# A change to a kernel

A Trainium2 kernel in raw Bass. Each change is traced through the code before it is run; then its result is given, and at the end why.

## The inputs

From the reference program:

~~~python
kernel_name = 'mk_decoder_preln_d4_seqx_r8_3357f6'
~~~

The reference program's inputs, by name, type and shape:

~~~text
x: float32 [8, 128, 128]
ctx_1024: float32 [8, 128, 128]
mask_BxSxS2_bf0: bool [8, 128, 128]
L0_attn_Wq: float32 [128, 1024]
L0_attn_Wkv: float32 [128, 64]
L0_attn_null_kv: float32 [64]
L0_attn_Wout: float32 [1024, 128]
L0_xattn_Wk: float32 [128, 128]
L0_xattn_bk: float32 [128]
L0_xattn_Wq: float32 [128, 128]
L0_xattn_bq: float32 [128]
L0_xattn_Wv: float32 [128, 128]
L0_xattn_bv: float32 [128]
L0_xattn_W1: float32 [128, 512]
L0_xattn_b1: float32 [512]
L0_xattn_W2: float32 [512, 128]
L0_xattn_b2: float32 [128]
L0_ffn_w_gate: float32 [512, 128]
L0_ffn_w_up: float32 [512, 128]
L0_ffn_w_down: float32 [128, 512]
L1_attn_in_proj_w: float32 [644, 128]
L1_attn_conv_w: float32 [384, 4]
L1_attn_conv_b: float32 [384]
L1_attn_init_states: float32 [4, 64, 64]
L1_attn_dt_bias: float32 [4]
L1_attn_A_log: float32 [4]
L1_attn_D: float32 [4]
L1_attn_norm_w: float32 [256]
L1_attn_out_proj_w: float32 [128, 256]
L1_xattn_wq_w: float32 [128, 128]
L1_xattn_wq_b: float32 [128]
L1_xattn_wk_w: float32 [128, 128]
L1_xattn_wk_b: float32 [128]
L1_xattn_wv_w: float32 [128, 128]
L1_xattn_wv_b: float32 [128]
L1_xattn_wo_w: float32 [128, 128]
L1_xattn_wo_b: float32 [128]
L1_ffn_router_scale: float32 [128]
L1_ffn_router_w: float32 [128, 8]
L1_ffn_gating_w: float32 [8, 2, 256, 128]
L1_ffn_linear_w: float32 [8, 256, 128]
L1_ffn_per_expert_scale: float32 [8]
L2_attn_Wq: float32 [128, 768]
L2_attn_Wk: float32 [128, 768]
L2_attn_Wv: float32 [128, 1536]
L2_attn_Wg: float32 [128, 1536]
L2_attn_Wo: float32 [1536, 128]
L2_attn_conv_q: float32 [768, 4]
L2_attn_conv_k: float32 [768, 4]
L2_attn_conv_v: float32 [1536, 4]
L2_attn_Wgk: float32 [128, 12]
L2_attn_Wb: float32 [128, 12]
L2_attn_b_b: float32 [12]
L2_attn_A_log: float32 [12]
L2_attn_dt_bias: float32 [12]
L2_attn_g_norm_weight: float32 [128]
L2_xattn_w_q: float32 [128, 128]
L2_xattn_b_q: float32 [128]
L2_xattn_w_k: float32 [128, 128]
L2_xattn_b_k: float32 [128]
L2_xattn_w_v: float32 [128, 128]
L2_xattn_b_v: float32 [128]
L2_xattn_w_o: float32 [128, 128]
L2_xattn_b_o: float32 [128]
L2_ffn_router_w: float32 [64, 128]
L2_ffn_correction_bias: float32 [64]
L2_ffn_up_w: float32 [64, 128, 64]
L2_ffn_down_w: float32 [64, 64, 128]
L2_ffn_shared_up_w: float32 [128, 256]
L2_ffn_shared_down_w: float32 [256, 128]
L3_attn_w_r: float32 [128, 128]
L3_attn_w_k: float32 [128, 128]
L3_attn_w_v: float32 [128, 128]
L3_attn_w_g: float32 [128, 128]
L3_attn_w_o: float32 [128, 128]
L3_attn_time_maa_k: float32 [128]
L3_attn_time_maa_v: float32 [128]
L3_attn_time_maa_r: float32 [128]
L3_attn_time_maa_g: float32 [128]
L3_attn_time_decay: float32 [16]
L3_attn_time_faaaa: float32 [16]
L3_attn_ln_g: float32 [128]
L3_attn_ln_b: float32 [128]
L3_xattn_Wq: float32 [128, 128]
L3_xattn_Wk: float32 [128, 128]
L3_xattn_Wv: float32 [128, 128]
L3_xattn_Wo: float32 [128, 128]
L3_ffn_W1: float32 [8, 128, 512]
L3_ffn_b1: float32 [8, 512]
L3_ffn_W2: float32 [8, 512, 128]
L3_ffn_b2: float32 [8, 128]
L3_ffn_Wr: float32 [128, 8]
L3_ffn_br: float32 [8]
~~~

## The kernel

This version passes the check below. Parts that the changes do not touch are left out, as marked.

~~~python
import numpy as np
import concourse.bass as bass
from concourse import mybir
F32 = mybir.dt.float32
BF16 = mybir.dt.bfloat16
U8 = mybir.dt.uint8
ALU = mybir.AluOpType
ACT = mybir.ActivationFunctionType
X = mybir.AxisListType.X
B, T, D = 8, 128, 128
H, HD = 16, 8
TOK = B * T
HALF = 512
# ... lines 14 to 21 left out
def pipeline(engine, step, per, lag, units=None):
# ... lines 23 to 55 left out
def bc(ap, axis, n):
    a = ap.unsqueeze(axis)
    shape = list(a.shape)
    shape[axis] = n
    return a.to_broadcast(shape)
def rows_of(ap, n):
    return ap.rearrange("p (a b) -> p a b", a=n)
def layer_norm(nc, g, st, loads, awaited):
    norm = Norm(nc, g, st, name="first_")
    with nc.Block() as block:
# ... lines 66 to 83 left out
        def _(act):
            for half in range(2):
                norm.keep(act, half, g.bank[half])
# ... lines 87 to 91 left out
def turn_context(nc, g, loads):
    with Stage(nc, "context") as st:
        ctx = st.sb("ctx", [T, B, D])
        loaded, turned = st.sem("loaded"), st.sem("turned")
        with nc.Block() as block:
# ... lines 97 to 113 left out
            def _(act):
                for half in range(2):
                    act.wait_ge(turned, half + 1)
                    nc.scalar.activation(g.ctxT[:, half * HALF:(half + 1) * HALF], g.bank[half][:], ACT.Copy)
            @block.vector
            def _(dve):
# ... lines 120 to 124 left out
                nc.vector.tensor_reduce(g.in_group[:], g.const["head"].rearrange("p (i r) -> p r i", r=4), X, ALU.add)
# ... lines 126 to 132 left out
class Norm:
    def __init__(self, nc, g, st, ahead=False, name="norm_"):
        self.nc, self.g = nc, g
        name = "ahead_" if ahead else name
        (self.var_ready, self.rstd_ready, self.h_ready, self.turned, self.hT_kept) = (
            st.sem(name + s) for s in ("var_ready", "rstd_ready", "h_ready", "turned", "hT_kept"))
        self.stats, self.moments, self.var, self.rstd, self.power = g.norm_scratch
        self.rooted, self.scaled, self.kept = 0, 0, 0
        if not ahead:
# ... lines 142 to 147 stand in the diff
            return
        for n in range(4 * half, 4 * half + 4):
            nc.vector.bn_stats(self.stats[:, n, :], g.x[:, n, :])
        dve.drain()
        for n in range(4 * half, 4 * half + 4):
            nc.vector.bn_aggr(self.moments[:, n, :], self.stats[:, n, :])
        dve.drain()
        b = slice(4 * half, 4 * half + 4)
        nc.vector.tensor_scalar(self.var[:, b], self.moments[:, b, 1], eps, None, ALU.add).then_inc(self.var_ready, 1)
    def invert(self, pool, half):
        if half < self.rooted:
            return
        b = slice(4 * half, 4 * half + 4)
        pool.wait_ge(self.var_ready, half + 1 - self.rooted)
        self.nc.gpsimd.tensor_tensor(self.rstd[:, b], self.var[:, b], self.power[:, b], ALU.pow).then_inc(self.rstd_ready, 1)
    def scale(self, dve, half):
        nc, g = self.nc, self.g
        if half < self.scaled:
            return
        if half >= self.rooted:
            dve.wait_ge(self.rstd_ready, half + 1 - self.rooted)
        for n in range(4 * half, 4 * half + 4):
            nc.vector.tensor_scalar(g.h[:, n, :], g.x[:, n, :], self.moments[:, n, 0:1], self.rstd[:, n:n + 1],
                                    ALU.subtract, ALU.mult).then_inc(self.h_ready, 1)
    def turn(self, pe, half, bank):
        if half < self.kept:
            return
        for j in range(4):
            if half >= self.scaled:
                pe.wait_ge(self.h_ready, 4 * (half - self.scaled) + j + 1)
            last = self.nc.tensor.transpose(bank[:, j * T:(j + 1) * T], self.g.h[:, 4 * half + j, :], self.g.ident)
        last.then_inc(self.turned, 1)
    def await_turned(self, engine, half):
        if half >= self.kept:
            engine.wait_ge(self.turned, half + 1 - self.kept)
    def keep(self, act, half, bank):
        if half < self.kept:
            return
        self.await_turned(act, half)
        self.nc.scalar.activation(self.g.hT[:, half * HALF:(half + 1) * HALF], bank[:], ACT.Copy).then_inc(self.hT_kept, 1)
    def await_kept(self, engine, half):
        if half >= self.kept:
            engine.wait_ge(self.hT_kept, half + 1 - self.kept)
def multi_query_attention(nc, g, w, st):
    NH, DH, Q = 16, 64, 4
    UNITS = B * NH // Q
    SCALE = DH ** -0.5
    W = T + 2
    norm, ahead = Norm(nc, g, st), Norm(nc, g, st, ahead=True)
    qT, kvT, kv = st.sb("qT", [128, NH // 2, TOK]), st.sb("kvT", [128, B, W]), st.sb("kv", [T, B, DH])
    causal, null_wide = st.sb("causal", [T, W], BF16), st.sb("null_wide", [128, T])
    top, shift, sums, inv = (st.sb(s, [T, 4, Q]) for s in ("top", "shift", "sums", "inv"))
    p, pT, oT = st.sb("p", [T, 4, Q, W]), st.sb("pT", [T, 3, Q * T]), st.sb("oT", [128, 4, 2 * T])
    (made, kept_act, kept_dve, null_ready, null_done, scored, shifted, exped, inverted, normed, turned, pT_kept_act,
     pT_kept_dve, mixed, oT_kept, projected, added) = (
        st.sem(s) for s in ("made", "kept_act", "kept_dve", "null_ready", "null_done", "scored", "shifted", "exped",
                            "inverted", "normed", "turned", "pT_kept_act", "pT_kept_dve", "mixed", "oT_kept",
                            "projected", "added"))
    bank = g.bank
# ... lines 207 to 223 left out
        j, half = (Q0.index(i), 0) if i in Q0 else (Q1.index(i), 1)
# ... lines 225 to 230 left out
    with nc.Block() as block:
# ... lines 232 to 235 left out
        def _(pool):
# ... lines 237 to 245 left out
            for m in range(UNITS):
                pool.wait_ge(inverted, m + 1)
                nc.gpsimd.tensor_tensor(p[:, m % 4, :, 0:T], p[:, m % 4, :, 0:T], bc(inv[:, m % 4, :], 2, T),
                                        ALU.mult).then_inc(normed, 1)
# ... lines 250 to 252 left out
        def _(pe):
            def make(i, lhsT, half):
                if i >= 4:
                    await_kept(pe, i - 4)
                nc.tensor.matmul(part(i)[:], lhsT, g.hT[:, half * HALF:(half + 1) * HALF], start=True, stop=True).then_inc(made, 1)
            def make_queries(i):
                j, half = (Q0.index(i), 0) if i in Q0 else (Q1.index(i), 1)
                make(i, w["wq"][:, j * 128:(j + 1) * 128], half)
            def make_values(i, half):
                await_kept(pe, i - 4)
                for j in range(4):
                    b = 4 * half + j
                    last = nc.tensor.matmul(part(i)[:, j * DH:(j + 1) * DH], g.hT[:, b * T:(b + 1) * T],
                                            w["wkv2"][:, 0:DH], start=True, stop=True)
                last.then_inc(made, 1)
            def scores(s):
# ... lines 269 to 279 left out
                if s >= 3:
                    pe.wait_ge(exped, s - 2)
# ... lines 282 to 290 left out
                last.then_inc(scored, 1)
            def turn(m):
                pe.wait_ge(normed, m + 1)
                if m >= 1:
                    await_pT(pe, m - 1)
                for i in range(Q):
                    last = nc.tensor.transpose(tps[:, i * T:(i + 1) * T], p[:, m % 4, i, 0:T], g.ident)
                last.then_inc(turned, 1)
            def mix(m):
                await_pT(pe, m)
                if m >= 1:
                    pe.wait_ge(oT_kept, m)
                if m >= 3:
                    pe.wait_ge(added, (m - 1) // 2)
# ... lines 305 to 308 left out
            def project(h):
                pe.wait_ge(oT_kept, min(2 * h + 3, UNITS))
                if h >= 1:
                    pe.wait_ge(added, h)
                for m in (2 * h, 2 * h + 1):
                    for j in range(2):
                        pair = 2 * (m % 4) + j
                        last = nc.tensor.matmul(out_bank, oT[:, m % 4, j * T:(j + 1) * T],
                                                w["wout"][:, pair * D:(pair + 1) * D],
                                                start=(m % 2 == 0 and j == 0), stop=(m % 2 == 1 and j == 1))
                last.then_inc(projected, 1)
# ... lines 320 to 344 left out
            for s in range(2, UNITS + 6):
# ... lines 346 to 353 left out
                if s == 32:
                    pe.wait_ge(exped, 30)
                    ahead.turn(pe, 0, bank[4])
        @block.scalar
        def _(act):
            def keep_hT(half):
                act.wait_ge(norm.turned, half + 1)
                nc.scalar.activation(g.hT[:, half * HALF:(half + 1) * HALF], part(3 * half)[:], ACT.Copy).then_inc(kept_act, 1)
            def keep_queries(i):
                act.wait_ge(made, MADE.index(i) + 1)
                nc.scalar.activation(queries(i), part(i)[:], ACT.Copy).then_inc(kept_act, 1)
            def weigh(s):
# ... lines 366 to 369 left out
                for a in range(2):
                    for j in range(2):
                        i = 2 * a + j
                        last = nc.scalar.activation(p[:, s % 4, i, 0:T + 1], bank[k + a][:, j * W:j * W + T + 1], ACT.Exp,
                                                    bias=shift[:, s % 4, i:i + 1], scale=SCALE,
                                                    accum_out=sums[:, s % 4, i:i + 1])
                last.then_inc(exped, 1)
# ... lines 377 to 401 left out
        def _(dve):
            def keep_keys(i, half):
                dve.wait_ge(made, MADE.index(i) + 1)
                nc.vector.tensor_copy(keys(half), rows_of(part(i)[:], 4)).then_inc(kept_dve, 1)
            def keep_queries(i):
                dve.wait_ge(made, MADE.index(i) + 1)
                nc.vector.tensor_copy(queries(i), part(i)[:]).then_inc(kept_dve, 1)
            def keep_values(i, half):
                dve.wait_ge(made, MADE.index(i) + 1)
                nc.vector.tensor_tensor(kv[:, 4 * half:4 * half + 4, :], rows_of(part(i)[:, 0:4 * DH], 4),
                                        bc(w["null_row"][:, 0:DH], 1, 4), ALU.subtract).then_inc(kept_dve, 1)
            def find_shift(s):
                dve.wait_ge(scored, s + 1)
                nc.vector.tensor_reduce(top[:, s % 4, :].rearrange("p (a j) -> p a j", a=2), both_banks(s), X, ALU.max)
                dve.drain()
                nc.vector.tensor_scalar(shift[:, s % 4, :], top[:, s % 4, :], -SCALE, None, ALU.mult).then_inc(shifted, 1)
            def invert(m):
                dve.wait_ge(exped, m + 1)
                nc.vector.reciprocal(inv[:, m % 4, :], sums[:, m % 4, :]).then_inc(inverted, 1)
# ... lines 421 to 425 left out
            def keep_mixed(m):
# ... lines 427 to 429 left out
                nc.vector.tensor_copy(oT[:, m % 4, :], oT_bank).then_inc(oT_kept, 1)
            def add(h):
                dve.wait_ge(projected, h + 1)
                nc.vector.tensor_tensor(g.x[:, h // 2, :], g.x[:, h // 2, :], out_bank, ALU.add).then_inc(added, 1)
            norm.take_moments(dve, 0)
            norm.take_moments(dve, 1)
            norm.scale(dve, 0)
            norm.scale(dve, 1)
            keep_keys(KV0, 0)
# ... lines 439 to 441 left out
            keep_queries(Q0[1])
            keep_queries(Q0[3])
            keep_values(VAL0, 0)
            find_shift(0)
            keep_queries(Q0[5])
            keep_queries(Q0[7])
            find_shift(1)
            invert(0)
            keep_keys(KV1, 1)
            keep_queries(Q1[1])
            keep_queries(Q1[3])
            invert(1)
            keep_queries(Q1[5])
            keep_queries(Q1[7])
            keep_values(VAL1, 1)
            for s in range(2, UNITS + 6):
# ... lines 458 to 463 left out
                if 2 <= s - 1 < UNITS:
                    invert(s - 1)
                if 0 <= s - 4 < UNITS:
                    keep_mixed(s - 4)
                if s == 24:
                    dve.drain()
                    ahead.take_moments(dve, 0)
                if s == 29:
                    dve.wait_ge(norm.turned, 2)
# ... lines 473 to 480 stand in the diff
    ks, values = st.sb("ks", [128, 4, TOK]), st.sb("values", [T, B, H, 4 * HD])
    shift, kT, minus = st.sb("shift", [128, 4]), st.sb("kT", [128, HALF]), st.sb("minus", [128, 4, T])
    slots = values[:].rearrange("p b (j s) (t d) -> p (b j) (s t) d", s=2, d=HD)[:, :, 0::5, :]
    counters = values[:].rearrange("p b (j s) d -> p (b j) (s d)", s=2)[:, :, 2 * HD::4 * HD + 1]
    qT, oT = st.sb("qT", [128, TOK]), st.sb("oT", [128, TOK])
# ... lines 486 to 503 stand in the diff
        return t[:, half * HALF:(half + 1) * HALF]
    with nc.Block() as block:
        @block.sync
        def _(sp):
            start_loads(sp, st.loads, [])
        @block.gpsimd
        def _(pool):
            if mask_source is not None:
                pool.wait_ge(g.mask_loaded, 16)
# ... lines 513 to 526 stand in the diff
            nc.gpsimd.memset(counters[:, 32:64, :], 1.0).then_inc(cleared, 1)
            pool.wait_ge(kT_kept, 1)
            nc.gpsimd.tensor_tensor(ks[:, :, HALF:TOK], bc(kT[:], 1, 4), bc(g.in_group[:], 2, HALF),
                                    ALU.mult).then_inc(k_kept_too, 1)
            if last_bias:
                pool.wait_ge(norm.h_ready, 4 * (2 - norm.scaled))
                nc.gpsimd.tensor_tensor(g.x[:], g.x[:], bc(w["bo"], 1, B), ALU.add).then_inc(biased, 1)
            if carries:
# ... lines 535 to 542 stand in the diff
                    b = 4 * half + j
                    last = nc.tensor.matmul(v_bank[half][:, j * D:(j + 1) * D], g.ctxT[:, b * T:(b + 1) * T], w["wv"],
                                            start=False, stop=True, skip_group_check=True)
# ... lines 546 to 557 stand in the diff
                if n >= 1:
                    pe.wait_ge(topT_kept, n)
                if n >= 3:
                    pe.wait_ge(raw_kept, n - 2)
                if n >= 4:
                    pe.wait_ge(oT_kept, n - 3)
                if mask is not None:
                    if n == 0 and mask_source is not None:
                        pe.wait_ge(mask_ready, 1)
                    for i in range(G):
                        nc.tensor.matmul(score[i][:], g.ident_bf[:], bc(mask(n), 1, 4), start=True, stop=False)
                for i in range(G):
                    rows = slice(32 * i, 32 * i + 32)
                    nc.tensor.matmul(score[i][:], qT[rows, n * T:(n + 1) * T], ks[rows, :, n * T:(n + 1) * T],
                                     start=mask is None, stop=True).then_inc(scored, 1)
            def flip_scores(n):
# ... lines 574 to 586 stand in the diff
                                         skip_group_check=True)
                for r in range(4):
                    for i in range(G):
                        rows = slice(32 * i, 32 * i + 32)
                        nc.tensor.matmul(flip[i][:, r * T:(r + 1) * T], ks[rows, r, n * T:(n + 1) * T],
                                         qT[rows, n * T:(n + 1) * T], start=(mask is None and r == 0), stop=False,
                                         skip_group_check=True)
                for r in range(4):
                    for i in range(G):
                        rows = slice(32 * i, 32 * i + 32)
                        last = nc.tensor.matmul(flip[i][:, r * T:(r + 1) * T], minus[rows, r, :], topT[rows, :],
# ... lines 598 to 600 left out
            def mix_values(n):
                pe.wait_ge(exped, G * (n + 1))
# ... lines 603 to 607 left out
                            h = 8 * R + 2 * j + s
                            last = nc.tensor.matmul(mix[32 * j:32 * j + 32, R * T:(R + 1) * T], values[:, n, h, :],
                                                    pT[:, n % 2, h, :], start=(s == 0), stop=(s == 1))
                last.then_inc(mixed, 1)
            def turn_out(n):
# ... lines 613 to 626 stand in the diff
                if n + 1 < B:
                    pe.wait_ge(exped, G * (n + 1) + 1)
                for R in range(2):
                    last = nc.tensor.transpose(turned_bank[:, R * T:(R + 1) * T], raw[:, R, :], g.ident)
                last.then_inc(turned, 1)
# ... lines 632 to 653 stand in the diff
                    scores(k)
                if 0 <= k - 1 < B:
# ... lines 656 to 679 stand in the diff
            def keep_values(half):
                act.wait_ge(cleared, half + 1)
                act.wait_ge(v_made, half + 1)
                nc.scalar.activation(slots[:, 32 * half:32 * half + 32], v_bank[half][:].rearrange("p (m s d) -> p m s d", s=2, d=HD),
                                     ACT.Copy).then_inc(v_kept, 1)
            def weigh(n, banks):
                if n >= 2:
                    act.wait_ge(mixed, n - 1)
                for i in banks:
                    act.wait_ge(flipped, G * n + i + 1)
                    nc.scalar.activation(pT[:, n % 2, 4 * i:4 * i + 4, :], rows_of(flip[i][:], 4), ACT.Exp,
                                         scale=scale).then_inc(exped, 1)
            def keep_out(n):
                act.wait_ge(o_turned, n + 1)
                nc.scalar.activation(oT[:, n * T:(n + 1) * T], o_bank, ACT.Copy).then_inc(oT_kept, 1)
            def keep_raw(n):
                act.wait_ge(mixed, n + 1)
# ... lines 697 to 728 stand in the diff
                for i in range(G):
                    dve.wait_ge(scored, G * n + i + 1)
                    nc.vector.tensor_reduce(top[:, 32 * i:32 * i + 32:HD], rows_of(score[i][:], 4), X,
                                            ALU.max).then_inc(topped, 1)
# ... lines 733 to 735 left out
            def normalise(n):
# ... lines 737 to 740 left out
                nc.vector.tensor_tensor(o[:], heads[:, :, 0:2 * HD].rearrange("p m (s d) -> p m s d", s=2),
                                        bc(inv[:], 3, HD), ALU.mult).then_inc(normed, 1)
            def add(n):
                if n == 0 and last_bias:
# ... lines 745 to 769 stand in the diff
def cross_attention(nc, g, w, st):
    small_head_attention(nc, g, w, st, HD ** -0.5, g.ctxT, out_weight=w["wo"])
def masked_cross_attention(nc, g, w, st):
    mask = st.sb("mask", [T, B, T], BF16)
    small_head_attention(nc, g, w, st, HD ** -0.5, g.ctxT, lambda n: mask[:, n, :], (mask, g.mask8), out_weight=w["wo"])
def attention_with_mlp(nc, g, w, st):
    NJ = 4
    bank = g.bank
    oT, hid = small_head_attention(nc, g, w, st, 1.0, g.hT, lambda n: g.shifted_bf[:, 0, :])
    up, kept, down = st.sem("up"), st.sem("kept"), st.sem("down")
    ahead = Norm(nc, g, st, ahead=True)
    ternary = TernaryWeights(nc, g, st)
    with nc.Block() as block:
        @block.gpsimd
        def _(pool):
            ahead.invert(pool, 0)
        @block.tensor
        def _(pe):
            for m in range(2 * NJ):
                j, half = m % NJ, m // NJ
                if m >= 6:
                    pe.wait_ge(kept, m - 5)
                if m == 5:
                    ternary.average(pe, bank[7])
                nc.tensor.matmul(bank[m % 6][:], w["w1"][:, j * 128:(j + 1) * 128],
                                 oT[:, half * HALF:(half + 1) * HALF], start=True, stop=True).then_inc(up, 1)
            for b in range(B):
                if b % 4 == 0:
                    pe.wait_ge(kept, NJ * (b // 4 + 1))
# ... lines 799 to 807 left out
        def _(act):
            for m in range(2 * NJ):
                j, half = m % NJ, m // NJ
                act.wait_ge(up, m + 1)
                nc.scalar.activation(hid[:, j, half * HALF:(half + 1) * HALF], bank[m % 6][:], ACT.Gelu,
                                     bias=w["b1"][:, j:j + 1]).then_inc(kept, 1)
        @block.vector
        def _(dve):
            def add(half):
                b = slice(4 * half, 4 * half + 4)
                dve.wait_ge(down, half + 1)
                nc.vector.tensor_tensor(g.x[:, b, :], g.x[:, b, :], rows_of(bank[6 + half][:], 4), ALU.add)
# ... lines 820 to 825 left out
            ahead.take_moments(dve, 0)
            add(1)
    g.norm_rooted = 1
class TernaryWeights:
# ... lines 830 to 834 left out
    def sum_rows(self, dve):
# ... lines 836 to 840 left out
        nc.vector.tensor_scalar(rowsum[:], rowsum[:], 1.0 / (HALF * D), None, ALU.mult).then_inc(self.summed, 1)
# ... lines 842 to 857 left out
class SoftmaxRouter:
    E = 8
    def __init__(self, nc, g, w, st):
        self.nc, self.g, self.w = nc, g, w
        E = self.E
        self.combine = st.sb("combine", [T, B, E])
        self.logit, self.best, self.keep = st.sb("logit", [T, B, E]), st.sb("best", [T, B, 8]), st.sb("keep", [T, B, E])
        self.total, self.combT = st.sb("total", [T, B]), st.sb("combT", [E, TOK])
        self.made, self.centered, self.exped, self.routed, self.combine_turned, self.combT_kept, self.biases = (
            st.sem(s) for s in ("made", "centered", "exped", "routed", "combine_turned", "combT_kept", "biases"))
# ... lines 868 to 889 left out
    def scalar(self, act):
        act.wait_ge(self.centered, 1)
        self.nc.scalar.activation(self.logit[:], self.logit[:], ACT.Exp).then_inc(self.exped, 1)
    def keep_weights(self, act):
        act.wait_ge(self.combine_turned, 1)
        for half in range(2):
# ... lines 896 to 898 left out
    def vector(self, dve):
        nc, g, w, E = self.nc, self.g, self.w, self.E
        logit, best, keep, total = self.logit, self.best, self.keep, self.total
# ... lines 902 to 911 left out
        dve.wait_ge(self.exped, 1)
# ... lines 913 to 918 left out
        nc.vector.tensor_tensor(self.combine[:], keep[:], bc(total[:], 2, E), ALU.mult).then_inc(self.routed, 1)
    def add_biases(self, dve):
        dve.wait_ge(self.biases, 1)
        for half in range(2):
            b = slice(4 * half, 4 * half + 4)
            self.nc.vector.tensor_tensor(self.g.x[:, b, :], self.g.x[:, b, :], rows_of(self.g.bank[6 + half][:], 4), ALU.add)
class RenormedRouter:
    E = 8
    def __init__(self, nc, g, w, st):
        self.nc, self.g, self.w = nc, g, w
        E = self.E
# ... lines 930 to 932 left out
        self.logit, self.best, self.keep = st.sb("logit", [T, B, E]), st.sb("best", [T, B, 8]), st.sb("keep", [T, B, E])
        self.total, self.fix = st.sb("total", [T, B]), st.sb("fix", [T, B])
        self.power_set, self.squared, self.rms_ready, self.router_ready, self.made, self.centered, self.exped = (
            st.sem(s) for s in ("power_set", "squared", "rms_ready", "router_ready", "made", "centered", "exped"))
# ... lines 937 to 949 left out
    def scalar(self, act):
        act.wait_ge(self.centered, 1)
        self.nc.scalar.activation(self.logit[:], self.logit[:], ACT.Exp).then_inc(self.exped, 1)
# ... lines 953 to 963 left out
    def vector(self, dve):
        nc, g, w, E = self.nc, self.g, self.w, self.E
        logit, best, keep, total, fix = self.logit, self.best, self.keep, self.total, self.fix
# ... lines 967 to 977 left out
        dve.wait_ge(self.exped, 1)
# ... lines 979 to 991 left out
class GroupedRouter:
    E, G, SCALE = 64, 8, 2.5
    def __init__(self, nc, g, w, st):
        self.nc, self.g, self.w = nc, g, w
        E, G = self.E, self.G
        self.combine = st.sb("combine", [T, B, E])
        self.score, self.biased, self.chosen, self.rest = (st.sb(s, [T, B, E]) for s in ("score", "biased", "chosen", "rest"))
# ... lines 999 to 1019 left out
    def score_groups(self, dve, half):
        nc, G = self.nc, self.G
        score, biased, chosen, rest = (self.of(t, half) for t in (self.score, self.biased, self.chosen, self.rest))
# ... lines 1023 to 1038 left out
        nc, G = self.nc, self.G
# ... lines 1040 to 1055 left out
    def choose_experts(self, dve, half):
        nc = self.nc
        biased, rest, best = (self.of(t, half) for t in (self.biased, self.rest, self.best))
# ... lines 1059 to 1064 left out
    def weigh_experts(self, dve, half):
        nc = self.nc
        score, chosen, rest, combine = (self.of(t, half) for t in (self.score, self.chosen, self.rest, self.combine))
# ... lines 1068 to 1081 left out
def many_experts(nc, g, w, st):
    SHARED, TILES, AHEAD, BATCH, RING = 2, 32, 20, 4, 3
    PER_HALF = SHARED + TILES
    UNITS = 2 * PER_HALF
    norm, route = Norm(nc, g, st), GroupedRouter(nc, g, w, st)
    bank = g.bank
# ... lines 1088 to 1098 left out
        half, j = k // PER_HALF, k % PER_HALF
        return half, j < SHARED, (TILES + j if j < SHARED else j - SHARED)
    def weighed_before(k):
        half, j = k // PER_HALF, k % PER_HALF
# ... lines 1103 to 1250 left out
def gated_experts(nc, g, w, st):
    E, TILES = 8, 2
    norm, route = Norm(nc, g, st), RenormedRouter(nc, g, w, st)
    bank = g.bank
    act_out, aT = st.sb("act_out", [128, 2, TILES, HALF]), st.sb("aT", [128, 2, TILES, HALF])
    hidden, activated, gated, summed, added = (st.sem(s) for s in ("hidden", "activated", "gated", "summed", "added"))
# ... lines 1257 to 1260 left out
    with nc.Block() as block:
# ... lines 1262 to 1270 left out
        def _(pe):
# ... lines 1272 to 1280 left out
            def project_down(m):
                half, ex, u = unit(m)
                pe.wait_ge(gated, TILES * (m + 1))
                if m >= 2:
                    pe.wait_ge(added, m - 1)
# ... lines 1286 to 1317 left out
        def _(dve):
# ... lines 1319 to 1327 left out
            def weigh(m):
# ... lines 1329 to 1336 left out
                last.then_inc(added, 1)
# ... lines 1338 to 1348 left out
def wide_experts(nc, g, w, st):
    E, TILES = 8, 4
    norm, route = Norm(nc, g, st), SoftmaxRouter(nc, g, w, st)
    bank = g.bank
    rows, shift = st.sb("rows", [E * TILES, 128]), st.sb("shift", [128, E * TILES])
    aT = st.sb("aT", [128, 2, TILES, HALF])
    rows_loaded, rows_turned, shift_kept, hidden, activated, summed, added = (
# ... lines 1356 to 1361 left out
    with nc.Block() as block:
# ... lines 1363 to 1409 left out
        def _(act):
# ... lines 1411 to 1415 left out
            for m in range(UNITS):
# ... lines 1417 to 1421 left out
                for j in range(TILES):
                    act.wait_ge(hidden, TILES * m + j + 1)
                    nc.scalar.activation(aT[:, u, j, :], up[j][:], ACT.Gelu,
                                         bias=shift[:, TILES * ex + j:TILES * ex + j + 1]).then_inc(activated, 1)
# ... lines 1426 to 1449 left out
def ternary_ffn(nc, g, w, st):
    INNER, PAIRS = HALF, B // 2
    bank, wq, unit = g.bank, g.ternary_wq, g.ternary_unit
    norm, ahead = Norm(nc, g, st), Norm(nc, g, st, ahead=True)
# ... lines 1454 to 1460 left out
    quantised, h_turned, hqT_kept, hidden, silu_ready, prod_ready, inverted, scaled, rounded, prod_turned, prodT_kept, made, added = (
# ... lines 1462 to 1464 left out
    with nc.Block() as block:
# ... lines 1466 to 1474 left out
        def _(pe):
# ... lines 1476 to 1501 left out
            def project(q):
                for u in range(2):
                    pe.wait_ge(prodT_kept, 2 * q + u + 1)
                    if q >= 1:
                        pe.wait_ge(added, 2 * q + u - 1)
                    for j in range(4):
                        last = nc.tensor.matmul(out[u][:, 0:D], prodT[:, u, j, :], wq[:, 2, j * D:(j + 1) * D],
                                                start=(j == 0), stop=(j == 3))
                    last.then_inc(made, 1)
# ... lines 1511 to 1531 left out
            def scale(q):
                act.wait_ge(inverted, q + 1)
                if q >= 1:
                    act.wait_ge(rounded, q)
                for u in range(2):
                    n = 2 * q + u
                    last = nc.scalar.activation(prodf[:, u, :], prod[:, q % 2, u, :], ACT.Copy, scale=inv2[:, n:n + 1])
                last.then_inc(scaled, 1)
# ... lines 1540 to 1593 left out
            def add(q):
                for n in (2 * q, 2 * q + 1):
                    dve.wait_ge(made, n + 1)
                    nc.vector.scalar_tensor_tensor(g.x[:, n, :], out[n % 2][:, 0:D], out_scale[:, n:n + 1], g.x[:, n, :],
                                                   ALU.mult, ALU.add).then_inc(added, 1)
# ... lines 1599 to 1620 left out
def time_mix(nc, g, w, st):
    bank = g.bank
    QUARTERS, PAIR, GROUP = B // 2, 2 * T, 4
    norm, ahead = Norm(nc, g, st), Norm(nc, g, st, ahead=True)
    hTp = st.sb("hTp", [D, B, T + 1])
    one_minus = st.sb("one_minus", [D, 4])
    own, earlier = st.sb("own", [D, 4, D]), st.sb("earlier", [D, 4, D])
    kT, gateT = st.sb("kT", [D, TOK]), st.sb("gateT", [D, TOK])
# ... lines 1629 to 1643 left out
     var_ready, rstd_ready, rstd_turned, rstdT_kept, spread, scaled, gated, made, added) = (st.sem(x) for x in names)
    R, K, V, G = range(4)
    turn_bank, r_bank, k_bank, v_bank, g_bank = bank[0:2], (bank[2], bank[7]), (bank[3], bank[6]), (bank[4], bank[7]), bank[6:8]
    score, y_bank, c_bank, small_bank, last_bank = bank[0:4], bank[4], bank[5], bank[6], (bank[7], *bank[0:3])
# ... lines 1648 to 1653 left out
    with nc.Block() as block:
# ... lines 1655 to 1687 left out
        def _(pe):
# ... lines 1689 to 1754 left out
            def project(q):
                pe.wait_ge(gated, q + 1)
                for i in range(2):
                    last = nc.tensor.matmul(last_bank[q][:, PAIR + i * D:PAIR + (i + 1) * D], z[:, q % 2, i * T:(i + 1) * T], w["w_o"],
                                            start=True, stop=True)
                last.then_inc(made, 1)
# ... lines 1761 to 1813 left out
        def _(act):
# ... lines 1815 to 1829 left out
            def keep_values(half):
                act.wait_ge(cleared, half + 1)
                act.wait_ge(v_made, half + 1)
                nc.scalar.activation(slots[:, 4 * half:4 * half + 4].rearrange("p b j s d -> p (b j) s d"),
                                     v_bank[half][:].rearrange("p (m s d) -> p m s d", s=4, d=HD), ACT.Copy).then_inc(v_kept, 1)
# ... lines 1835 to 1927 left out
            def scale(q):
                dve.wait_ge(spread, q + 1)
                if q >= 2:
                    dve.wait_ge(made, q - 1)
                nc.vector.scalar_tensor_tensor(z[:, q % 2, :], last_bank[q][:, 0:PAIR], ln_cols[:, 0:1], cT[:, q % 2, :],
                                               ALU.mult, ALU.mult).then_inc(scaled, 1)
                dve.drain()
                dve.wait_ge(g_kept, q // 2 + 1)
                nc.vector.scalar_tensor_tensor(z[:, q % 2, :], z[:, q % 2, :], ln_cols[:, 1:2], gateT[:, q * PAIR:(q + 1) * PAIR],
                                               ALU.add, ALU.mult).then_inc(gated, 1)
            def add(q):
                dve.wait_ge(made, q + 1)
                b = slice(2 * q, 2 * q + 2)
                nc.vector.tensor_tensor(g.x[:, b, :], g.x[:, b, :], rows_of(last_bank[q][:, PAIR:2 * PAIR], 2),
                                        ALU.add).then_inc(added, 1)
# ... lines 1943 to 1976 left out
    g.norm_scaled, g.norm_kept = 1, 0
# ... lines 1978 to 1989 left out
def state_space(nc, g, w, st):
    norm = Norm(nc, g, st)
    NH, DH, DS, TAPS = 4, 64, 64, 4
    DI = NH * DH
    bank = g.bank
# ... lines 1995 to 2102 left out
    staged, exponents, prods, decay_ready, pairs, summed, y_made, rms_ready, y_ready, y_turned, yT_kept, made, added = (
# ... lines 2104 to 2229 left out
def delta_rule(nc, g, w, st):
    norm, ahead = Norm(nc, g, st), Norm(nc, g, st, ahead=True)
    NH, DK, DV, TAPS, G, NB = 12, 64, 128, 4, 4, 32
    GROUPS = NH // G
    ORDER = (2, 3, 0, 1, 4, 5, 6, 7)
    FIRST = (2, 3, 4, 0, 1, 5, 6, 7)
    bank, banks = g.bank, g.banks
    TILES = [M for M in range(8 * GROUPS) if M < 8 or M % 8 < 4]
# ... lines 2238 to 2282 left out
     var_ready, rstd_ready, gated, o_turned, yT_kept, out_made, added) = (st.sem(x) for x in names)
# ... lines 2284 to 2330 left out
    with nc.Block() as block:
# ... lines 2332 to 2387 left out
                last = nc.gpsimd.tensor_copy(pick[:, i, 2 * i:2 * i + 2], g.const["half"])
# ... lines 2389 to 2416 left out
        def _(pe):
            def project(M):
                hg, m = M // 8, M % 8
                if M == 0:
                    norm.await_kept(pe, 0)
                if hg == 0:
                    if m >= 3:
                        tile_read(pe, M - 3)
                elif m < 2:
                    pe.wait_ge(p_ready, B * hg)
                else:
                    tile_read(pe, M - 2)
                for half in range(2):
                    if M == 0 and half == 1:
                        norm.await_kept(pe, 1)
                    last = nc.tensor.matmul(bank[pair_at(M) + half], weights_of(M)[0], g.hT[:, half * HALF:(half + 1) * HALF],
                                            start=True, stop=True)
                last.then_inc(proj, 1)
# ... lines 2435 to 3067 left out
    g.norm_scaled, g.norm_kept = 1, 1
# ... lines 3069 to 3079 left out
    g.banks = nc.alloc_psum_tensor("banks", [128, 8, HALF], F32)
    g.bank = [g.banks[:, n, :] for n in range(8)]
# ... lines 3082 to 3087 left out
    g.in_group, g.ones_slots = sb("in_group", [128, 4], F32), sb("ones_slots", [T, 4, 32], F32)
# ... lines 3089 to 3094 left out
    g.norm_rooted, g.norm_scaled, g.norm_kept = 0, 0, 0
# ... lines 3096 to 3106 left out
        elif name in ("L2_attn", "L3_ffn"):
            tile = g.region_b[:, 0:cols]
        elif name in first_b:
            at = sum(layouts[n][1] for n in first_b[:first_b.index(name)])
            tile = g.region_b[:, at:at + cols]
        elif name in last_c:
            at = sum(layouts[n][1] for n in last_c[:last_c.index(name)])
            tile = g.region_c[:, at:at + cols]
        elif name in first_c:
# ... lines 3116 to 3187 left out
def attention_pieces(weights, biases=None):
# ... lines 3189 to 3192 left out
    bq, bk, bv, bo = biases
    return pieces + [("bq", column(bq)), ("bk", column(bk)), ("bv", every_row(bv)), ("bo", every_row(bo))]
def state_space_pieces(i):
    w_in, conv_w, conv_b = i["L1_attn_in_proj_w"], i["L1_attn_conv_w"], i["L1_attn_conv_b"]
    parts = ((0, 128), (128, 256), (256, 320), (320, 384))
    taps, shift = np.zeros((128, 4, 4), np.float32), np.zeros((128, 4), np.float32)
# ... lines 3199 to 3272 left out
~~~

## The check

Each version is built for the chip and then run in the instruction-level simulator with its race detector on. The run must end, and the outputs must be finite and agree with the reference within bounds. A version can fail by a data race, a semaphore race, a deadlock, NaN or inf, wrong values, a read of memory that it has not written, or a refusal by the build. The simulator fills memory that was never written with NaN and refuses most reads of bytes that still belong to an earlier tile.

## Change 1, to the kernel above

~~~diff
--- before.py
+++ after.py
@@ -142,6 +142,9 @@
             self.scaled, self.kept = g.norm_scaled, g.norm_kept
             self.rooted = max(g.norm_rooted, self.scaled)
             g.norm_rooted, g.norm_scaled, g.norm_kept = 0, 0, 0
+    @staticmethod
+    def is_kept(g):
+        return g.norm_kept == 1
     def take_moments(self, dve, half, eps=1e-5):
         nc, g = self.nc, self.g
         if half < self.rooted:
@@ -473,8 +476,10 @@
                     ahead.scale(dve, 0)
     g.norm_scaled, g.norm_kept = 1, 1
 def small_head_attention(nc, g, w, st, scale, keys_from, mask=None, mask_source=None, out_weight=None):
-    LAST = B + 3
+    LAST = B + 4
     G = 4
+    split = Norm.is_kept(g)
+    FIRST = HALF // 2 if split else HALF
     carries = out_weight is not None
     norm = Norm(nc, g, st)
     ahead = Norm(nc, g, st, ahead=True) if carries else None
@@ -486,18 +491,19 @@
     top, topT = st.sb("top", [T, 128]), st.sb("topT", [128, T])
     pT, raw = st.sb("pT", [T, 2, H, T]), st.sb("raw", [128, 2, T])
     inv, o = st.sb("inv", [T, H // 2, 2]), st.sb("o", [T, H // 2, 2, HD])
-    (cleared, shift_ready, minus_ready, mask_ready, q_made, q_kept, k_made, k_kept, k_kept_too,
+    (cleared, shift_ready, minus_ready, mask_ready, q_made, q_kept, k_made, k_made_too, k_kept, k_kept_by_dve, k_kept_too,
      kT_kept, v_made, v_kept, biased, scored, topped, top_turned, topT_kept, flipped, exped, mixed, raw_kept, turned,
      normed, o_turned, oT_kept, projected, added) = (
         st.sem(s) for s in ("cleared", "shift_ready", "minus_ready", "mask_ready", "q_made",
-                            "q_kept", "k_made", "k_kept", "k_kept_too", "kT_kept", "v_made", "v_kept", "biased", "scored",
+                            "q_kept", "k_made", "k_made_too", "k_kept", "k_kept_by_dve", "k_kept_too", "kT_kept", "v_made", "v_kept", "biased", "scored",
                             "topped", "top_turned", "topT_kept", "flipped", "exped", "mixed", "raw_kept", "turned",
                             "normed", "o_turned", "oT_kept", "projected", "added"))
     bank = g.bank
     score, flip = bank[0:4], bank[4:8]
+    k_bank_too = bank[3]
     mix, o_bank, top_bank = bank[0], bank[1][:, 0:T], bank[3][:, 0:T]
     turned_bank, out_bank = bank[4], bank[5][:, 0:D]
-    hT_bank, q_bank, k_bank, v_bank = (bank[0], bank[4]), (bank[2], bank[5]), (bank[1], bank[6]), (bank[3], bank[7])
+    hT_bank, q_bank, k_bank, v_bank = (bank[0], bank[4]), (bank[2], bank[7]), (bank[1], bank[6]), (bank[7], bank[5])
     keys_here = keys_from is g.hT
     last_bias = "bo" in w.places and out_weight is not None
     def half_of(t, half):
@@ -513,14 +519,14 @@
                 nc.gpsimd.tensor_scalar(mask_source[0][:], mask_source[1][:], NEG, None, ALU.mult).then_inc(mask_ready, 1)
             pool.wait_ge(w.loaded, 16)
             nc.gpsimd.tensor_tensor(shift[:], g.in_group[:], w["bk"].to_broadcast([128, 4]), ALU.mult).then_inc(shift_ready, 1)
+            norm.invert(pool, 0)
+            nc.gpsimd.memset(top[:], 0.0)
+            nc.gpsimd.tensor_scalar(minus[:], bc(g.in_group[:], 2, T), -1.0, None, ALU.mult).then_inc(minus_ready, 1)
+            norm.invert(pool, 1)
             for b in range(4):
                 nc.gpsimd.memset(values[:, b, :, :], 0.0)
-            nc.gpsimd.memset(top[:], 0.0)
-            nc.gpsimd.tensor_scalar(minus[:], bc(g.in_group[:], 2, T), -1.0, None, ALU.mult).then_inc(minus_ready, 1)
             pool.drain()
             nc.gpsimd.memset(counters[:, 0:32, :], 1.0).then_inc(cleared, 1)
-            norm.invert(pool, 0)
-            norm.invert(pool, 1)
             for b in range(4, B):
                 nc.gpsimd.memset(values[:, b, :, :], 0.0)
             pool.drain()
@@ -535,8 +541,13 @@
                 ahead.invert(pool, 0)
         @block.tensor
         def _(pe):
-            def make_keys(half):
-                nc.tensor.matmul(k_bank[half][:], w["wk"], half_of(keys_from, half), start=True, stop=True).then_inc(k_made, 1)
+            def make_first_keys():
+                nc.tensor.matmul(k_bank[0][:, 0:FIRST], w["wk"], keys_from[:, 0:FIRST], start=True, stop=True).then_inc(k_made, 1)
+                if split:
+                    nc.tensor.matmul(k_bank_too[:, 0:HALF - FIRST], w["wk"], keys_from[:, FIRST:HALF],
+                                     start=True, stop=True).then_inc(k_made_too, 1)
+            def make_more_keys():
+                nc.tensor.matmul(k_bank[1][:], w["wk"], half_of(keys_from, 1), start=True, stop=True).then_inc(k_made, 1)
             def make_values(half):
                 nc.tensor.matmul(v_bank[half][:], g.ident, bc(w["bv"], 1, 4), start=True, stop=False, skip_group_check=True)
                 for j in range(4):
@@ -546,12 +557,15 @@
                 last.then_inc(v_made, 1)
             def make_queries(half):
                 norm.await_kept(pe, half)
+                if half == 1:
+                    pe.wait_ge(v_kept, 1)
                 nc.tensor.matmul(q_bank[half][:], w["wq"], half_of(g.hT, half), start=True, stop=True).then_inc(q_made, 1)
             def scores(n):
                 if n == 0:
                     pe.wait_ge(q_kept, 1)
                     pe.wait_ge(k_kept, 4)
-                    pe.wait_ge(v_kept, 1)
+                if n == 0 and split:
+                    pe.wait_ge(k_kept_by_dve, 4)
                 if n == 4:
                     pe.wait_ge(q_kept, 2)
                     pe.wait_ge(k_kept_too, 1)
@@ -574,13 +588,15 @@
                 pe.wait_ge(topT_kept, n + 1)
                 if n == 0:
                     pe.wait_ge(v_kept, 2)
+                    pe.wait_ge(kT_kept, 1)
+                    pe.wait_ge(q_kept, 2)
                     pe.wait_ge(minus_ready, 1)
                 if n >= 1:
                     pe.wait_ge(exped, G * n)
                 if n >= 2:
                     pe.wait_ge(normed, n - 1)
-                if n >= 3 and out_weight is not None:
-                    pe.wait_ge(added, n - 2)
+                if n >= 4 and out_weight is not None:
+                    pe.wait_ge(added, n - 3)
                 if mask is not None:
                     for i in range(G):
                         nc.tensor.matmul(flip[i][:], mask(n), bc(g.ident_bf[:], 1, 4), start=True, stop=False,
@@ -613,14 +629,16 @@
                 pe.wait_ge(normed, n + 1)
                 if n + 3 < B:
                     pe.wait_ge(topped, G * (n + 3) + 2)
+                if n >= 1:
+                    pe.wait_ge(oT_kept, n)
                 nc.tensor.transpose(o_bank, o[:].rearrange("p m s d -> p (m s d)"), g.ident).then_inc(o_turned, 1)
             def turn_top(n):
                 pe.wait_ge(topped, G * (n + 1))
                 nc.tensor.transpose(top_bank, top[:], g.ident).then_inc(top_turned, 1)
             def project(n):
                 pe.wait_ge(oT_kept, n + 1)
-                if n + 2 < B:
-                    pe.wait_ge(exped, G * (n + 2) + 2)
+                if n + 3 < B:
+                    pe.wait_ge(exped, G * (n + 3) + 2)
                 nc.tensor.matmul(out_bank, oT[:, n * T:(n + 1) * T], out_weight, start=True, stop=True).then_inc(projected, 1)
             def turn_mixed(n):
                 pe.wait_ge(raw_kept, n + 1)
@@ -632,22 +650,25 @@
             pe.wait_ge(w.loaded, 16)
             if norm.kept:
                 make_queries(0)
+                make_first_keys()
+            elif keys_here:
+                norm.turn(pe, 0, hT_bank[0])
+                make_queries(0)
+                make_first_keys()
+            else:
+                make_first_keys()
+            make_values(0)
             if not keys_here:
-                make_keys(0)
-            if norm.scaled and not norm.kept:
+                make_more_keys()
+            make_values(1)
+            if not norm.kept and not keys_here:
                 norm.turn(pe, 0, hT_bank[0])
-            make_values(0)
-            if not norm.scaled:
-                norm.turn(pe, 0, hT_bank[0])
-            if not norm.kept:
                 make_queries(0)
-            if keys_here:
-                make_keys(0)
             scores(0)
             norm.turn(pe, 1, hT_bank[1])
             make_queries(1)
-            make_keys(1)
-            make_values(1)
+            if keys_here:
+                make_more_keys()
             turn_top(0)
             for k in range(1, LAST):
                 if k < B:
@@ -656,24 +677,27 @@
                     flip_scores(k - 1)
                 if 0 <= k - 2 < B:
                     mix_values(k - 2)
+                if k < B:
+                    turn_top(k)
                 if 0 <= k - 3 < B:
                     turn_out(k - 3)
-                if k < B:
-                    turn_top(k)
-                if 0 <= k - 3 < B and out_weight is not None:
-                    project(k - 3)
+                if carries and k == B + 2:
+                    ahead.turn(pe, 0, score[2])
+                if 0 <= k - 4 < B and out_weight is not None:
+                    project(k - 4)
                 if 0 <= k - 2 < B:
                     turn_mixed(k - 2)
-                if carries and k == B:
-                    ahead.turn(pe, 0, score[2])
         @block.scalar
         def _(act):
             def keep_keys():
                 act.wait_ge(shift_ready, 1)
                 act.wait_ge(k_made, 1)
                 for r in range(4):
-                    nc.scalar.activation(ks[:, r, 0:HALF], k_bank[0][:], ACT.Identity, bias=shift[:, r:r + 1],
+                    nc.scalar.activation(ks[:, r, 0:FIRST], k_bank[0][:, 0:FIRST], ACT.Identity, bias=shift[:, r:r + 1],
                                          scale=g.in_group[:, r:r + 1]).then_inc(k_kept, 1)
+            def keep_more_keys():
+                act.wait_ge(k_made, 2)
+                nc.scalar.activation(kT[:], k_bank[1][:], ACT.Identity, bias=w["bk"]).then_inc(kT_kept, 1)
             def keep_queries(half):
                 act.wait_ge(q_made, half + 1)
                 nc.scalar.activation(half_of(qT, half), q_bank[half][:], ACT.Identity, bias=w["bq"]).then_inc(q_kept, 1)
@@ -697,32 +721,40 @@
                 nc.scalar.activation(raw[:], rows_of(mix[:, 0:2 * T], 2), ACT.Copy).then_inc(raw_kept, 1)
             if norm.kept:
                 keep_queries(0)
+            elif keys_here:
+                norm.keep(act, 0, hT_bank[0])
+                keep_queries(0)
+            keep_keys()
+            if not norm.kept and not keys_here:
+                norm.keep(act, 0, hT_bank[0])
+                keep_queries(0)
+            keep_values(0)
             if not keys_here:
-                keep_keys()
-            norm.keep(act, 0, hT_bank[0])
-            if not norm.kept:
-                keep_queries(0)
-            if keys_here:
-                keep_keys()
-            keep_values(0)
+                keep_more_keys()
+            keep_values(1)
             norm.keep(act, 1, hT_bank[1])
             keep_queries(1)
-            act.wait_ge(k_made, 2)
-            nc.scalar.activation(kT[:], k_bank[1][:], ACT.Identity, bias=w["bk"]).then_inc(kT_kept, 1)
-            keep_values(1)
+            if keys_here:
+                keep_more_keys()
             for k in range(1, LAST):
                 if 0 <= k - 1 < B:
                     weigh(k - 1, (0, 1))
+                if 0 <= k - 2 < B:
+                    keep_raw(k - 2)
                 if 0 <= k - 3 < B:
                     keep_out(k - 3)
-                if 0 <= k - 2 < B:
-                    keep_raw(k - 2)
                 if 0 <= k - 1 < B:
                     weigh(k - 1, (2, 3))
-                if carries and k == B:
+                if carries and k == B + 2:
                     ahead.keep(act, 0, score[2])
         @block.vector
         def _(dve):
+            def keep_keys():
+                dve.wait_ge(shift_ready, 1)
+                dve.wait_ge(k_made_too, 1)
+                for r in range(4):
+                    nc.vector.tensor_scalar(ks[:, r, FIRST:HALF], k_bank_too[:, 0:HALF - FIRST], g.in_group[:, r:r + 1], shift[:, r:r + 1],
+                                            ALU.mult, ALU.add).then_inc(k_kept_by_dve, 1)
             def find_top(n):
                 if n >= 1:
                     dve.wait_ge(top_turned, n)
@@ -745,25 +777,27 @@
                     dve.wait_ge(biased, 1)
                 dve.wait_ge(projected, n + 1)
                 nc.vector.tensor_tensor(g.x[:, n, :], g.x[:, n, :], out_bank, ALU.add).then_inc(added, 1)
+            if split:
+                keep_keys()
             norm.take_moments(dve, 0)
             norm.take_moments(dve, 1)
             norm.scale(dve, 0)
             norm.scale(dve, 1)
             dve.wait_ge(minus_ready, 1)
             for k in range(LAST):
+                if carries and k == 8:
+                    dve.drain()
+                    ahead.take_moments(dve, 0)
+                if carries and k == 9:
+                    norm.await_turned(dve, 1)
+                    ahead.scale(dve, 0)
                 if k < B:
                     find_top(k)
                     keep_top(k)
-                if 0 <= k - 3 < B and out_weight is not None:
-                    add(k - 3)
+                if 0 <= k - 4 < B and out_weight is not None:
+                    add(k - 4)
                 if 0 <= k - 2 < B:
                     normalise(k - 2)
-                if carries and k == 7:
-                    dve.drain()
-                    ahead.take_moments(dve, 0)
-                if carries and k == 8:
-                    norm.await_turned(dve, 1)
-                    ahead.scale(dve, 0)
     if carries:
         g.norm_scaled, g.norm_kept = 1, 1
     return oT, ks
~~~

### Trace

1. Hunks in order.
- `is_kept` reads `g.norm_kept`.
- `LAST` goes from B+3 to B+4 (12). `split` and `FIRST` (256 or 512) are new.
- Semaphores `k_made_too` and `k_kept_by_dve` are new. `k_bank_too` is bank 3, `q_bank` becomes (2, 7), `v_bank` becomes (7, 5).
- Pool: `norm.invert`, `top` and `minus` move ahead of the `values` memsets.
- PE: first keys are split; `make_queries(1)` waits on `v_kept`; waits change in `scores(0)`, `flip_scores`, `turn_out` and `project`. The prologue is reordered. In the loop `turn_top` precedes `turn_out`, `project(k - 4)` replaces `project(k - 3)`, and `ahead.turn` moves to k = 10.
- ACT: the prologue is reordered, `keep_raw` precedes `keep_out`, and `ahead.keep` moves to k = 10.
- DVE: `keep_keys` is new, `add(k - 4)` replaces `add(k - 3)`, and the `ahead` work moves to the starts of k = 8 and 9.

2. Does `split` see the flag before it is cleared? `split = Norm.is_kept(g)` stands above `norm = Norm(nc, g, st)`, which zeroes the flag. With `split` true, `norm.kept` is 1, so `make_queries(0)` waits on nothing in `await_kept` and hT half 0 already exists. Closed.

3. Who writes ks columns 0:512? With `split`, ACT writes 0:256 (`k_kept` to 4) and DVE writes 256:512 (`k_kept_by_dve` to 4), from banks 1 and 3. `scores(0)` waits for both counts before any score matmul, so those reads and the reuse of banks 1 and 3 are covered. Both DVE scalars are [128, 1] fp32 SBUF columns, legal with a PSUM input by the VectorE pages. `shift` is awaited by `dve.wait_ge(shift_ready, 1)`.

4. Prologue banks. Bank 7 holds `v_bank[0]`, then `q_bank[1]`: `if half == 1: pe.wait_ge(v_kept, 1)` orders them. Before `flip_scores(0)` takes banks 4 to 7, bank 4 (hT) is covered by `await_kept` in `make_queries(1)`, bank 5 by `v_kept` 2, bank 6 by `kT_kept` 1 and bank 7 by `q_kept` 2. Bank 0, used by `norm.turn(pe, 0, ...)`, is covered through `make_queries(0)`.

5. Can the prologue lock up? With `split`, DVE waits for `shift_ready` (Pool, before any `invert`) and `k_made_too` (PE, after only `w.loaded`). DVE then takes moments, Pool inverts, clears `values` and gives `cleared`; ACT's `keep_values` proceeds. Pool's `kT_kept` wait stands after both `cleared` increments. With neither kept nor keys here, PE's `norm.turn(pe, 0, ...)` needs at most `h_ready`, which Pool and DVE supply without PE. With `keys_here`, keys half 1 follow `make_queries(1)`, which awaits hT half 1. No cycle appears.

6. Loop progress at k = 5: `scores(5)` needs `topT_kept` 5, `raw_kept` 3 and `oT_kept` 2, all from iteration 4 or earlier. `flip_scores(4)` needs `normed` 3 (`normalise(2)`, DVE iteration 4) and `added` 1 (`add(0)`, DVE iteration 4). `turn_top(5)` needs `find_top(5)`, `turn_out(2)` needs `normed` 3, and `project(1)` needs `oT_kept` 2 and `exped` 18 (`weigh(4, (0, 1))`). No wait points ahead of its producer. Lines 603 to 607 inside `mix_values` are left out; nothing below rests on them.

7. Is bank 5 safe between flips and projections? `out_bank` is bank 5 and so is `flip[1]`. At iteration k, `flip_scores(k - 1)` with n = k-1 waits `added` n-3 = k-4, covering `add(k - 5)`, the reader of the last projection. First trip, k = 5: `added` 1 covers `add(0)`. `project(k - 4)` waits `exped` 4(k-1)+2, covering ACT's read of `flip[1]`. For k = 8, `project(4)` waits 30 and `flip_scores(7)` had waited `added` 4. Closed through k = 8.

8. What orders consecutive projections after the flips end? `project(n)` overwrites bank 5 with `start=True`, while `add(n - 1)` reads it.
- k = 9: `project(5)` needs `add(4)`. `turn_out(6)` stands ahead of it on PE and waits `normed` 7, set by `normalise(6)` in DVE iteration 8, after `add(4)` in that same iteration. Ordered.
- k = 10: `project(6)` needs `add(5)`. `turn_out(7)` waits `normed` 8, set by `normalise(7)` in DVE iteration 9, after `add(5)`. Ordered.
- k = 11: `project(7)` needs `add(6)`. `turn_out(8)` is outside `0 <= k - 3 < B`, and scores, flips, mixes and `turn_top` are all past B. What is left is `pe.wait_ge(oT_kept, n + 1)`, value 8; `if n + 3 < B` is 10 < 8, false.

9. Does `oT_kept` 8 imply `add(6)`? It comes from `keep_out(7)` at ACT k = 10, which waits `o_turned` 8, from `turn_out(7)` on PE. That waited for `normed` 8 and `oT_kept` 7. `normalise(7)` is in DVE iteration 9, where of the adds only `add(5)` precedes it. `add(6)` is in DVE iteration 10 and waits `projected` 7, which `project(6)` raises after `turn_out(7)` was issued. So `oT_kept` 8 can arrive before `add(6)` starts. In the old order `normalise(n)` followed `add(n - 1)` in its iteration, so `normed` gave the order; the shift of `add` by one removes it.

10. Could `ahead.turn(pe, 0, score[2])` at k = 10 supply it? It waits on `h_ready` from `ahead.scale`, at the start of DVE iteration 9, before `add(5)`. `turn_mixed` has no trip at k = 10 or 11. PE's own order says nothing of DVE. So PE's write of bank 5 by `project(7)` and DVE's read by `add(6)` are unordered, on the same bytes. The Trainium skill's PSUM page says TensorE and VectorE on one bank and quadrant at the same time is a collision, not an arbitrated wait.

11. The other moves. `ahead.take_moments` at k = 8 reads x rows 0 to 3, whose adds ended in iteration 7, with a drain between. `ahead.turn` uses bank 2, idle since `find_top(7)`. `turn_out`'s new `oT_kept` n wait covers `o_bank`.

12. The fault lies in every call with `out_weight`, at the final trip: no increment chain links `add(6)` to `project(7)`. The missing edge holds on any schedule, so a race detector should report it before values matter. No earlier deadlock or unwritten read was found. The forecast is a data race on bank 5.

Verdict before the run: it fails with a data race (chance of passing: 5 in 100).

### Result

The version failed with a data race.

~~~text
PsumBankConflict: PSUM bank conflict (core 0): DVE READ(banks) and the earlier PE WRITE(banks) both use PSUM bank 5, partitions 0-31, and nothing orders them: the earlier instruction is PE instruction #1812 and engine DVE is only synchronized with PE instructions through #1811.
Prior Instruction I-4602 :  PE Matmult wait:S[L1_xattn_oT_kept]>=8 out=[dt.float32@banks_set+2560:[[4096, 128], [1, 128]]] in=[dt.float32@region_c_set+1828:[[2214, 128], [1, 128]], dt.float32@L1_xattn_oT_set+896:[[1024, 128], [1, 128]]] start_tensor_calc=True stop_tensor_calc=True tile_size=(128, 128) tile_position=(0, 0)  update:S[L1_xattn_projected]++1
Current Instruction I-4923 : DVE TensorTensor wait:S[L1_xattn_projected]>=7 out=[dt.float32@x_set+768:[[1024, 128], [1, 128]]] in=[dt.float32@x_set+768:[[1024, 128], [1, 128]], dt.float32@banks_set+2560:[[4096, 128], [1, 128]]] op=AluOpType.add  update:S[L1_xattn_added]++1
~~~

## Trying a fix

Steps 8 and 9 found it: PE #1812, waiting `oT_kept` >= 8, is `project(7)`; the DVE instruction waiting `projected` >= 7 is `add(6)`. Both use bank 5. `project` must await `added` n, in the branch where its `exped` wait ends.

~~~diff
--- before.py
+++ after.py
@@ -640,4 +640,6 @@
                 if n + 3 < B:
                     pe.wait_ge(exped, G * (n + 3) + 2)
+                else:
+                    pe.wait_ge(added, n)
                 nc.tensor.matmul(out_bank, oT[:, n * T:(n + 1) * T], out_weight, start=True, stop=True).then_inc(projected, 1)
             def turn_mixed(n):
~~~

For n = 5, 6 and 7, `added` n means `add(n - 1)` has finished reading bank 5; for smaller n, `flip_scores(n + 3)` already waits for that count. No cycle appears: `add(n - 1)` needs `project(n - 1)`, one PE iteration earlier, and the later increment needs `project(n)` itself. The remaining risk is a second fault in another stage or in a left-out line, which the early stop hid. Chance of passing: 85 in 100.

The patched version passed the check.

The run confirms that ordering `project(7)` behind `add(6)` cures the fault; the patched version was not run on a chip. For n = 5 and 6 the new `added` wait repeats an order that `normed` already gave, so only n = 7 gains one. It gives up no part of the change: the overlap that it removes, of `add(6)` with `project(7)`, is the fault itself.

## Why change 1 failed

The deciding rule comes from the message and the PSUM page of the Trainium skill: two engines on one bank and quadrant must be ordered, since hardware does not arbitrate. In the passing kernel `add(k - 3)` preceded `normalise(k - 2)`, so the `normed` 8 that `turn_out(7)` awaited implied `add(6)` before `project(7)`. A chip could collide or overwrite the projection before it is added (not run).

The trace in hindsight. Steps 8 and 9 decided it, and both hold. The result also bears out step 10: `ahead.turn` gives no order for the pair. The closed steps on the prologue and on progress agree with the patched version, which passes without changing those lines. Step 6 leaves aside the omitted lines of `mix_values`, and the finding does not rest on them.

To carry over. When a pipelined consumer is moved past other work on its engine, recount each trip, the final ones included, for the buffer that it reads: a wait on another stage's semaphore may have ordered write after read only through program order on the consumer's engine.
